# A change to a kernel

A Trainium2 kernel in raw Bass. Each change is traced through the code before it is run; then its result is given, and at the end why.

## The inputs

From the reference program:

~~~python
kernel_name = 'mk_prb_d2_jaxref_r8_741ee9'
~~~

The reference program's inputs, by name, type and shape:

~~~text
L0_attn_x: float32 [4, 1024, 128]
L0_attn_wq: float32 [128, 128]
L0_attn_bq: float32 [128]
L0_attn_wk: float32 [128, 128]
L0_attn_bk: float32 [128]
L0_attn_wv: float32 [128, 128]
L0_attn_bv: float32 [128]
L0_attn_wo: float32 [128, 128]
L0_attn_bo: float32 [128]
L0_ffn_router_w: float32 [7, 128]
L0_ffn_routing_bias: float32 [7]
L0_ffn_sw1: float32 [352, 128]
L0_ffn_sw2: float32 [128, 352]
L0_ffn_sw3: float32 [352, 128]
L0_ffn_ew1: float32 [7, 352, 128]
L0_ffn_ew2: float32 [7, 128, 352]
L0_ffn_ew3: float32 [7, 352, 128]
L1_attn_w_in: float32 [384, 128]
L1_attn_b_in: float32 [384]
L1_attn_w_out: float32 [128, 128]
L1_attn_b_out: float32 [128]
L1_ffn_theta: float32 [128, 128]
L1_ffn_phi: float32 [128, 128]
L1_ffn_theta_noise: float32 [128, 128]
L1_ffn_phi_noise: float32 [128, 128]
~~~

## The kernel

This version passes the check below. Parts that the changes do not touch are left out, as marked.

~~~python
from contextlib import ExitStack
import concourse.bass as bass
import numpy as np
from concourse import mybir
F32 = mybir.dt.float32
BF16 = mybir.dt.bfloat16
I32 = mybir.dt.int32
U32 = mybir.dt.uint32
ALU = mybir.AluOpType
ACT = mybir.ActivationFunctionType
AX = mybir.AxisListType.X
P = 128
B, N, D = 4, 1024, 128
H = 16
HD = D // H
NT = N // P
HEADS = B * H
GROUP = 4
GROUPS = HEADS // GROUP
PER_BATCH = H // GROUP
E, I = 7, 352
# ... lines 22 to 29 left out
SIDES = [slice(0, 64), slice(64, 128)]
# ... lines 31 to 58 left out
TWO_PI = [6.28125, 0.0019350051879882812, 3.0199159819e-07]
MAGIC = 12582912.0
HALVES = [slice(0, 512), slice(512, 1024)]
def bcast(ap, axis, n):
    return ap.unsqueeze(axis).to_broadcast([*ap.shape[:axis], n, *ap.shape[axis:]])
class Chain:
    def __init__(self, eng, sem, base=0):
        self.eng, self.sem, self.count = eng, sem, base
    def step(self, instruction):
        instruction.then_inc(self.sem, 1)
        self.count += 1
    def wait(self):
        self.eng.wait_ge(self.sem, self.count)
class Order:
    def __init__(self, full, free, tiles):
        self.full, self.free, self.tiles = full, free, tiles
        self.made, self.turn, self.slot, self.of = 0, [0] * len(free), 0, {}
    def again(self):
        new = Order(self.full, self.free, self.tiles)
        new.made, new.turn, new.slot, new.of = self.made, list(self.turn), self.slot, dict(self.of)
        return new
    def begin(self, pe, key, slot=None):
# ... lines 81 to 84 left out
        self.of[key] = (self.made, slot, self.turn[slot])
        self.made, self.turn[slot] = self.made + 1, self.turn[slot] + 1
        return self.tiles[slot]
    def filled(self, eng, key):
        made, slot, _ = self.of[key]
        eng.wait_ge(self.full, made + 1)
        return self.tiles[slot]
    def release(self, key):
        return self.free[self.of[key][1]]
    def emptied(self, eng, key):
        _, slot, turn = self.of[key]
        eng.wait_ge(self.free[slot], turn + 1)
    def all_free(self, eng):
        for slot, turn in enumerate(self.turn):
            if turn:
                eng.wait_ge(self.free[slot], turn)
def build(nc, d):
    with ExitStack() as ctx, ExitStack() as scores_ctx, ExitStack() as room:
        left = lambda n, s, t=F32: ctx.enter_context(nc.sbuf_tensor(n, s, t))
        right = lambda n, s, t=F32: room.enter_context(nc.sbuf_tensor(n, s, t, side="right"))
        sem = lambda n: nc.alloc_semaphore(name=n)
# ... lines 106 to 118 left out
        flag, within, counted_in = left("flag", [1, 1], I32), left("within", [P, 4]), left("counted_in", [1, 1])
        columns = left("columns", [P, 6])
        ones_col, power, bq0s, mcol, top, neg = (columns[:, i:i + 1] for i in range(6))
# ... lines 122 to 127 left out
        zeros = attg[:, :, :].rearrange("p t w -> p (t w)")
        scores = lambda n, s, t=F32: scores_ctx.enter_context(nc.sbuf_tensor(n, s, t))
        S = [scores(f"scores{i}", [P, CH * N]) for i in range(GROUP - 1)]
        with ExitStack() as own:
            setup = lambda n, s, t=F32: own.enter_context(nc.sbuf_tensor(n, s, t))
            ang, noise, turns = (setup(n, [P, 2, D]) for n in ("ang", "noise", "turns"))
# ... lines 134 to 139 left out
        with ExitStack() as own:
            late_room = lambda n, s, t=F32: own.enter_context(nc.sbuf_tensor(n, s, t))
            EX = [late_room(f"exp{i}", [P, 2, N]) for i in range(NT // 2)]
            X = [None] + [late_room(f"X{b}", [P, NT, D]) for b in range(1, B)]
# ... lines 144 to 146 left out
        early = packed("early", right)
        x0 = [right(f"x0_{i}", [P, NT, D]) for i in range(2)]
        xt0, qf0, kf0 = right("xt0", [P, N]), right("qf0", [P, N]), right("kf0", [P, N])
        qp0, kp0 = right("qp0", [P, 3, N], BF16), right("kp0", [P, 3, N], BF16)
        sq, sk = right("sq", [P, N]), right("sk", [P, N])
        sums, sump = right("sums", [64, N]), right("sump", [64, 3, N], BF16)
# ... lines 153 to 173 left out
        psum = lambda c, n, s: c.enter_context(nc.psum_tensor(n, s, F32))
        ring = [psum(ctx, f"ring{i}", [P, N]) for i in range(RING)]
        with ExitStack() as own:
            pvb = [psum(own, f"pvb{i}", [P, 512]) for i in range(2)]
        with ExitStack() as own:
            aux = psum(own, "aux", [P, N])
        angles_in, early_in, fixed_in, limit_in, rows_in, cs_stored = (
            sem(n) for n in ("angles_in", "early_in", "fixed_in", "limit_in", "rows_in", "cs_stored"))
        reduced, trig_done, filled_const, ones_made, ones_stored, places_clear, zeroed, scaled = (
            sem(n) for n in ("reduced", "trig_done", "filled_const", "ones_made", "ones_stored", "places_clear",
                             "zeroed", "scaled"))
        dve_steps, held, flag_ready = sem("dve_steps"), sem("held"), sem("flag_ready")
        pool_steps = sem("pool_steps")
        ring_full = sem("ring_full")
        ring_free = [sem(f"ring_free{i}") for i in range(RING + 1)]
        x_in, x_half = [sem(f"x_in{i}") for i in range(2)], sem("x_half")
        xg_stored = [sem(f"xg_stored{i}") for i in range(2)]
# ... lines 191 to 199 stand in the diff
        val_in = [sem(f"val_in{i}") for i in range(GROUP)]
        root_done, exp_done, pv_done, ot_ready, turned, rden_ready, att_ready, att_out = (
            sem(n) for n in ("root_done", "exp_done", "pv_done", "ot_ready", "turned", "rden_ready", "att_ready",
                             "att_out"))
        router_in, clipped, odds_ready, chosen, routed, tok_in, placed = (
            sem("r_" + n) for n in ("router_in", "clipped", "odds_ready", "chosen", "routed", "tok_in", "placed"))
        w_in, w_rest, xj_in, h1_done, gate_done, tanh_done, part_done, hid_done, y_out, y_stored = (
            sem("j_" + n) for n in ("w_in", "w_rest", "xj_in", "h1_done", "gate_done", "tanh_done", "part_done",
                                    "hid_done", "y_out", "y_stored"))
        late_in, X_in, at_in, ysh_in, yro_in = (sem("b_" + n) for n in ("late_in", "X_in", "at_in", "ysh_in", "yro_in"))
        based, att_added, shared_added, routed_added, var1, std1, xn1_ready, biased = (
            sem("b_" + n) for n in ("based", "att_added", "shared_added", "routed_added", "var", "std", "xn", "biased"))
        q_split1, k_split1, q_stored1, k_stored1, v1_out, mixed, mag_half = (
            sem("b_" + n) for n in ("q_split", "k_split", "q_stored", "k_stored", "v", "mixed", "mag_half"))
        zeroed1, exp1_done, summed, inv_done, w_done, weighed = (
            sem("a1_" + n) for n in ("zeroed", "exp", "summed", "inv", "w", "weighed"))
        stk1_in = [sem(f"stk1_in{i}") for i in range(GROUP)]
        mag_root, mag_added, f_added, out_done = (sem("f_" + n) for n in ("mag_root", "mag_added", "added", "out"))
        g_in, g_s, g_copied, g_root, g_max, g_exp, g_turn, g_pt, g_pv, g_rd, g_att, g_out, g_slot = (
            sem("g_" + n) for n in ("in", "s", "copied", "root", "max", "exp", "turn", "pt", "pv", "rd", "att",
                                    "out", "slot"))
        g1_in, g1_s, g1_max, g1_neg, g1_exp, g1_free = (
            sem("g1_" + n) for n in ("in", "s", "max", "neg", "exp", "free"))
        Q, K = 0, 1
        first_order = Order(ring_full, ring_free, [*(r[:] for r in ring), aux[:]])
# ... lines 225 to 230 left out
        def load_first_tokens(sp):
            for i, done in enumerate((x_in[0], x_half)):
                sp.dma_start(x0[0][:, 4 * i:4 * i + 4, :], rows_of("x", i * 4 * P, 4 * P)).then_inc(done, 16)
# ... lines 234 to 236 left out
        def store_stack(sp, layer, side, parts, b, done, lo=0, hi=P):
            dst = d[f"stack{layer}"][b * D + lo:b * D + hi]
            for part in range(3):
                n, r = 3 - part, PAIRS.index((0, part))
                src = bcast(parts[lo:hi, part, :], 1, n) if side == Q else parts[lo:hi, 0:n, :]
                sp.dma_start(dst[:, r:r + n, side, :], src).then_inc(done, 16)
        def store_sums(sp, b, done, lo=0, hi=H):
            sum_rows = d["sums0"][b * H + lo:b * H + hi]
            sp.dma_start(sum_rows[:, 0:3, 0, :], sump[lo:hi, :, :]).then_inc(done, 16)
            sp.dma_start(sum_rows[:, 3:6, 1, :], sump[32 + lo:32 + hi, :, :]).then_inc(done, 16)
        def store_prepared(sp, o, b):
            lo = GROUP if b == 0 else 0
            sp.wait_ge(q_split, b + 1)
            store_stack(sp, 0, Q, qp0, b, q_stored, lo * HD)
            o.emptied(sp, ("v0", b))
# ... lines 252 to 254 left out
            store_stack(sp, 0, K, kp0, b, k_stored, lo * HD)
        def store_prepared_sums(sp, b):
            sp.wait_ge(sump_ready, b + 1)
            store_sums(sp, b, sum_stored, GROUP if b == 0 else 0)
        def wait_prepared(sp, b):
            sp.wait_ge(q_stored, 48 * (b + 1))
            sp.wait_ge(k_stored, 48 * (b + 1))
            sp.wait_ge(sum_stored, 32 * (b + 1))
            sp.wait_ge(v_stored, 16 * (b + 1))
        def pe_turn0(pe, o, b):
            tile = o.begin(pe, ("turn0", b))
# ... lines 266 to 271 stand in the diff
            o.emptied(pe, ("turn0", b))
            for cols in HALVES:
                mm = nc.tensor.matmul(tile[:, cols], early["w" + name + "0"], xt0[:, cols], start=True, stop=True)
            mm.then_inc(ring_full, 1)
        def pe_value0(pe, o, b):
            tile = o.begin(pe, ("v0", b))
            for t in range(NT):
                mm = nc.tensor.matmul(tile[:, t * P:(t + 1) * P], xt0[:, t * P:(t + 1) * P], early["wv0"],
                                      start=True, stop=True)
            mm.then_inc(ring_full, 1)
        def pe_route0(pe, o, b):
            tile = o.begin(pe, ("route0", b))
            for t in range(NT):
                mm = nc.tensor.matmul(tile[:, t * 8:t * 8 + E], xt0[:, t * P:(t + 1) * P], early["rw"],
                                      start=True, stop=True)
            mm.then_inc(ring_full, 1)
        def pe_sums0(pe, o, b):
            tile = o.begin(pe, ("sums0", b))
# ... lines 290 to 301 stand in the diff
                if b:
                    dve.wait_ge(xn_ready, NT * b)
            if t == 4 and b == 0:
                dve.wait_ge(x_half, 16)
            st = nc.vector.bn_stats(stats[:, t, :], x0[b % 2][:, t, :])
# ... lines 307 to 315 left out
        def pool_deviation(pool, n, ready, done):
            pool.wait_ge(ready, n + 1)
            nc.gpsimd.tensor_tensor(rstd[:], mv[:, :, 1], power.to_broadcast([P, NT]), ALU.pow).then_inc(done, 1)
        def normalise0(eng, which, b):
            eng.wait_ge(std_ready, b + 1)
            for t in range(NT):
                which.tensor_scalar(x0[b % 2][:, t, :], x0[b % 2][:, t, :], mv[:, t, 0:1], rstd[:, t:t + 1],
                                    ALU.subtract, ALU.mult).then_inc(xn_ready, 1)
        def dve_keep_turned0(dve, o, b):
            tile = o.filled(dve, ("turn0", b))
            nc.vector.tensor_copy(xt0[:], tile).then_inc(o.release(("turn0", b)), 1)
# ... lines 327 to 333 stand in the diff
            nc.vector.tensor_scalar(kf0[:], tile, early["bk0"], None, ALU.add).then_inc(o.release(("k0", b)), 1)
        def dve_keep_v0(dve, o, b):
            tile = o.filled(dve, ("v0", b))
            dve.wait_ge(v_stored, 16 * b) if b else dve.wait_ge(filled_const, 3)
            for t in range(NT):
                va = nc.vector.tensor_tensor(vt[:, :, t, 0:HD], tile[:, t * P:(t + 1) * P].rearrange("p (h e) -> p h e", e=HD),
                                             early["bv0"].rearrange("p (h e) -> p h e", e=HD), ALU.add)
            va.then_inc(o.release(("v0", b)), 1)
        def dve_keep_route0(dve, o, b):
            tile = o.filled(dve, ("route0", b))
            nc.vector.tensor_tensor(LG[:, b * NT:(b + 1) * NT, :], tile[:, 0:64].rearrange("p (t e) -> p t e", e=8)[:, :, 0:E],
                                    bcast(fixed["rb"], 1, NT), ALU.add).then_inc(o.release(("route0", b)), 1)
        def dve_keep_sums0(dve, o, b):
            tile = o.filled(dve, ("sums0", b))
            dve.wait_ge(sump_ready, b)
            nc.vector.tensor_copy(sums[:], tile[0:64, :]).then_inc(o.release(("sums0", b)), 1)
        def pool_split0(pool, chain, f, parts, done):
            chain.step(nc.gpsimd.tensor_copy(parts[:, 0, :], f))
            chain.wait()
            chain.step(nc.gpsimd.tensor_tensor(f, f, parts[:, 0, :], ALU.subtract))
            chain.wait()
# ... lines 355 to 368 stand in the diff
            nc.gpsimd.tensor_tensor(sq[:], qf0[:], qf0[:], ALU.mult)
            o.emptied(pool, ("k0", b))
            nc.gpsimd.tensor_tensor(sk[:], kf0[:], kf0[:], ALU.mult).then_inc(sq_ready, 1)
            pool.wait_ge(q_stored, 48 * b)
            pool_split0(pool, chain, qf0[:], qp0, q_split)
            pool.wait_ge(k_stored, 48 * b)
            pool_split0(pool, chain, kf0[:], kp0, k_split)
        def pool_sums0(pool, o, chain, b):
            o.emptied(pool, ("sums0", b))
            pool.wait_ge(sum_stored, 32 * b)
            pool_split0(pool, chain, sums[:], sump, sump_ready)
# ... lines 380 to 430 stand in the diff
            slot = place % 2
            if j == 0:
                pe.wait_ge(stk_in[slot], 64 * (2 * group + place // 2 + 1))
            tile = o.begin(pe, ("qk", group, place, j))
            for side, cols in zip(SIDES, HALVES):
                mm = nc.tensor.matmul(tile[:, cols], stk0[slot][side, K, j * P:(j + 1) * P], stk0[slot][side, Q, cols],
                                      start=True, stop=True)
            mm.then_inc(ring_full, 1)
        def pe_values0(pe, group, place, j):
            if j == 0:
# ... lines 441 to 445 left out
                else:
                    pe.wait_ge(filled_const, 2)
                pe.wait_ge(exp_done, GROUP * group + place + 1)
            for c in range(4):
                mm = nc.tensor.matmul(pvb[place % 2][32 * c:32 * c + VW, 0:256], val[place][:, j, :],
# ... lines 451 to 453 left out
        def pe_turn_out0(pe, group, place):
            pe.wait_ge(ot_ready, GROUP * group + place + 1)
            for t in range(2):
                mm = nc.tensor.transpose(pvb[place % 2][:, 256 + t * P:256 + (t + 1) * P],
                                         ot[:, t * P:(t + 1) * P], ident)
            mm.then_inc(turned, 1)
        def dve_keep_distances(dve, o, group, place, j):
# ... lines 461 to 463 left out
            elif place == GROUP - 1 and j == 0:
                dve.wait_ge(cs_stored, 16)
                dve.wait_ge(ones_stored, 32)
            nc.vector.tensor_scalar(S[place][:, j * N:(j + 1) * N], tile, 1e-12, None,
                                    ALU.max).then_inc(o.release(("qk", group, place, j)), 1)
        def dve_take_out(dve, group, place):
            dve.wait_ge(pv_done, CHG * group + (place + 1) * CH)
            nc.vector.tensor_copy(ot[:], pvb[place % 2][:, 0:256]).then_inc(ot_ready, 1)
        def dve_divide(dve, group, place):
# ... lines 473 to 476 left out
            nc.vector.reciprocal(rden[:, place, :], t[:, :, HD]).then_inc(rden_ready, 1)
            dve.wait_ge(rden_ready, GROUP * group + place + 1)
            nc.vector.tensor_tensor(attg[:, :, place * HD:(place + 1) * HD], t[:, :, 0:HD],
                                    bcast(rden[:, place, :], 2, HD), ALU.mult).then_inc(att_ready, 1)
# ... lines 481 to 494 left out
        def act_exp0(act, group, place):
            act.wait_ge(root_done, GROUP * group + place + 1)
            nc.scalar.activation(S[place][:], S[place][:], ACT.Exp, scale=-1.0).then_inc(exp_done, 1)
        def clear_places(sp):
            sp.wait_ge(filled_const, 1)
# ... lines 500 to 521 left out
        def act_odds(act):
            act.wait_ge(clipped, 1)
            nc.scalar.activation(pr, LG[:, :, :], ACT.Exp, scale=-1.0).then_inc(odds_ready, 1)
        def pe_rank(pe, o):
# ... lines 526 to 530 left out
            nc.tensor.matmul(tile[:, 512:512 + TOK * E], all_ones, one_hot, start=True, stop=True).then_inc(ring_full, 1)
# ... lines 532 to 573 left out
        def dve_keep_ranks(dve, o):
# ... lines 575 to 578 left out
            nc.vector.tensor_copy(run[0], counts).then_inc(o.release(("rank", 0)), 1)
# ... lines 580 to 666 left out
        def pe_tokens(pe, o, v):
# ... lines 668 to 671 left out
            mm.then_inc(ring_full, 1)
        def pe_up(pe, o, v, e):
# ... lines 674 to 678 left out
            for j in range(JOBS):
# ... lines 680 to 684 left out
                mm.then_inc(ring_full, 1)
        def pe_hidden(pe, o, v, i):
# ... lines 687 to 692 left out
            mm.then_inc(ring_full, 1)
        def pe_down(pe, o, v, e):
# ... lines 695 to 702 left out
            mm.then_inc(ring_full, 1)
        def dve_keep_tokens(dve, o, v):
            tile = o.filled(dve, ("tokens", v))
            nc.vector.tensor_copy(xjt[:], tile[:, 0:JOBS * P]).then_inc(o.release(("tokens", v)), 1)
        def dve_keep_up(dve, o, v):
            for j in range(JOBS):
# ... lines 709 to 711 left out
                nc.vector.tensor_tensor(gate[:, j, :], h1[:, j, :], tile[:, 512:512 + I],
                                        ALU.mult).then_inc(o.release(("up", v, j)), 1)
        def act_tanh(act, o, v):
            o.emptied(act, ("up", v, JOBS - 1))
            nc.scalar.activation(h1, h1, ACT.Tanh, scale=0.5).then_inc(tanh_done, 1)
        def pool_hidden(pool, v):
            n = v - FIRST_JOBS + 1
            pool.wait_ge(tanh_done, n)
            nc.gpsimd.tensor_tensor(h1, h1, gate[:, :, :], ALU.mult).then_inc(part_done, 1)
            pool.wait_ge(part_done, n)
            nc.gpsimd.tensor_tensor(gate[:, :, :], gate[:, :, :], h1, ALU.add).then_inc(hid_done, 1)
        def dve_keep_hidden(dve, o, v, i):
            tile = o.filled(dve, ("hidden", v, i))
            pair = slice(2 * i, min(2 * i + 2, JOBS))
            nc.vector.tensor_copy(ht[:, pair, :], tile.rearrange("p (j w) -> p j w", w=512)[:, 0:pair.stop - pair.start, 0:3 * P]
                                  ).then_inc(o.release(("hidden", v, i)), 1)
        def dve_keep_down(dve, o, v):
            tile = o.filled(dve, ("down", v))
            dve.wait_ge(y_stored, 16 * (v - FIRST_JOBS))
            nc.vector.tensor_copy(yj[:, :, :], tile[:, 0:JOBS * P].rearrange("p (j c) -> p j c", c=D)
                                  ).then_inc(o.release(("down", v)), 1)
# ... lines 733 to 855 left out
        def dve_split_k1(dve, o, chain, b, i):
# ... lines 857 to 866 left out
            if i == 3:
                nc.vector.tensor_tensor(kp1[:, 2, :], kf1, kp1[:, 1, :], ALU.subtract).then_inc(k_split1, 1)
        def pe_value1(pe, o, b, slot):
# ... lines 870 to 875 left out
            mm.then_inc(ring_full, 1)
            yield
        def dve_keep_v1(dve, o, b):
            tile = o.filled(dve, ("v1", b))
            nc.vector.tensor_tensor(V1[b][:, :, :], tile.rearrange("p (t c) -> p t c", c=D),
                                    bcast(late["bv1"], 1, NT), ALU.add).then_inc(o.release(("v1", b)), 1)
        def pe_mix(pe, o, b, i, slot):
# ... lines 883 to 888 left out
            mm.then_inc(ring_full, 1)
            yield
        def dve_square_mix(dve, o, b, i):
            tile = o.filled(dve, ("mix", b, i))
            dve.wait_ge(mag_half, 2 * b + i)
            parts = tile.rearrange("p (t a c) -> p t a c", a=2, c=D)
            nc.vector.tensor_copy(ri, parts).then_inc(o.release(("mix", b, i)), 1)
# ... lines 896 to 910 left out
        def load_stack1(sp, n, done):
            sp.dma_start(stk1[n % GROUP][0:SUM_ROW], d["stack1"][n * HD:(n + 1) * HD].rearrange("e r s t -> (e r) s t")
                         ).then_inc(done, 16)
# ... lines 914 to 918 left out
        def pe_scores1(pe, o, n, i):
# ... lines 920 to 922 left out
            scores1(tile, n % GROUP, i).then_inc(ring_full, 1)
        def act_exp1(act, o, n, i):
# ... lines 925 to 930 left out
            if sum_by_act(n, i):
                if n >= 2 * GROUP:
                    act.wait_ge(w_done, n // GROUP - 1)
                nc.scalar.activation(EX[i // 2][:, i % 2, :], tile, ACT.Exp, scale=SCALE1,
                                     accum_out=den[n // GROUP % 2][:, n % GROUP, i:i + 1]
                                     ).then_inc(o.release(("qk1", n, i)), 1)
            else:
                nc.scalar.activation(EX[i // 2][:, i % 2, :], tile, ACT.Exp, scale=SCALE1
                                     ).then_inc(o.release(("qk1", n, i)), 1)
# ... lines 940 to 947 left out
        def dve_weigh(dve, u, sums_ready, count):
            side, b = u % 2, u // PER_BATCH
            dve.wait_ge(sums_ready, count)
            nc.vector.reciprocal(wsum[side][:], den[side][:]).then_inc(inv_done, 1)
            dve.wait_ge(inv_done, u + 1)
            nc.vector.tensor_tensor(wsum[side][:], wsum[side][:], den[side][:], ALU.mult).then_inc(w_done, 1)
# ... lines 954 to 959 left out
        def pe_turn_end(pe, o, b, slot):
# ... lines 961 to 966 left out
            mm.then_inc(ring_full, 1)
            yield
        def dve_keep_end(dve, o, b):
            tile = o.filled(dve, ("fturn", b))
            nc.vector.tensor_copy(fatt[:], tile).then_inc(o.release(("fturn", b)), 1)
        def pe_project_end(pe, o, b, slot):
# ... lines 973 to 979 left out
            mm.then_inc(ring_full, 1)
            yield
        def dve_add_end(dve, o, b):
            tile = o.filled(dve, ("fwo", b))
            dve.wait_ge(biased, b + 1)
            nc.vector.tensor_tensor(X[b][:, :, :], X[b][:, :, :], tile.rearrange("p (t c) -> p t c", c=D),
                                    ALU.add).then_inc(o.release(("fwo", b)), 1)
        def pe_turn_last(pe, o, half, slot):
# ... lines 988 to 992 left out
            mm.then_inc(ring_full, 1)
        def dve_keep_last(dve, o, half):
            tile = o.filled(dve, ("fturn", B - 1, half))
            nc.vector.tensor_copy(fatt[:, HALVES[half]], tile[:, 0:512]).then_inc(o.release(("fturn", B - 1, half)), 1)
        def pe_project_last(pe, o, half):
# ... lines 998 to 1002 left out
            mm.then_inc(ring_full, 1)
        def dve_add_last(dve, o, half):
            tile = o.filled(dve, ("fwo", B - 1, half))
            tokens_of = X[B - 1][:, 4 * half:4 * half + 4, :]
            nc.vector.tensor_tensor(tokens_of, tokens_of, tile[:, 0:512].rearrange("p (t c) -> p t c", c=D), ALU.add
                                    ).then_inc(o.release(("fwo", B - 1, half)), 1)
# ... lines 1009 to 1026 left out
        def general0(eng, which):
# ... lines 1028 to 1031 left out
            with eng.Fori(0, GROUPS) as u:
                with eng.Fori(0, GROUP) as h:
                    n = u * GROUP + h
                    if which == "sp":
                        eng.wait_ge(g_att, NT * n + 1)
                        eng.wait_ge(zeroed, 2)
# ... lines 1038 to 1043 left out
                    if which == "pool":
                        eng.wait_ge(g_att, NT * (n + 1) + 1)
                        eng.dma_start(d["att0"][bass.ds(u, 1), :, bass.ds(h * HD, HD)]
                                      .rearrange("o (t p) w -> p (o t) w", p=P),
                                      attg[:, :, 0:HD]).then_inc(g_out, 16)
                        eng.wait_ge(g_out, 16 * (n + 1))
                        eng.sem_inc(g_slot, 1)
                    for i in range(NT) if which in ("pe", "act", "dve") else ():
# ... lines 1052 to 1070 left out
                        if which == "dve":
# ... lines 1072 to 1075 left out
                            nc.vector.tensor_reduce(mcol, S[0][:, 0:N], axis=AX, op=ALU.min).then_inc(g_max, 1)
# ... lines 1077 to 1079 left out
                            nc.vector.reciprocal(rden[:, 0, 0:1], pvb[0][:, HD:VW]).then_inc(g_rd, 1)
# ... lines 1081 to 1083 left out
                            nc.vector.tensor_scalar(attg[:, i, 0:HD], pvb[0][:, 0:HD], rden[:, 0, 0:1], None,
                                                    ALU.mult).then_inc(g_att, 1)
                        if which == "act":
# ... lines 1087 to 1089 left out
                            nc.scalar.activation(S[0][:, 0:N], S[0][:, 0:N], ACT.Exp, bias=mcol,
                                                 scale=-1.0).then_inc(g_exp, 1)
        def general1(eng, which, u):
            for h in range(GROUP):
# ... lines 1094 to 1099 left out
                for i in range(NT):
# ... lines 1101 to 1107 left out
                    if which == "dve":
                        eng.wait_ge(g1_s, k + 1)
                        nc.vector.tensor_reduce(top, ring[0][:], axis=AX, op=ALU.max).then_inc(g1_max, 1)
                        eng.wait_ge(g1_max, k + 1)
                        nc.vector.tensor_scalar(neg, top, -SCALE1, None, ALU.mult).then_inc(g1_neg, 1)
# ... lines 1113 to 1149 left out
        def count_turns(pool, steps):
            pool.wait_ge(angles_in, 64)
            steps.step(nc.gpsimd.tensor_tensor(ang[:, :, :], ang[:, :, :], noise[:, :, :], ALU.add))
            steps.wait()
            for i, quarter in ((0, 0.25), (1, 0.0)):
                steps.step(nc.gpsimd.tensor_scalar(turns[:, i, :], ang[:, i, :],
                                                   float(1 / (2 * np.pi)), quarter, ALU.mult, ALU.add))
            steps.wait()
# ... lines 1158 to 1170 stand in the diff
                                    ).then_inc(reduced, 1)
        orders = []
        block = ctx.enter_context(nc.Block())
# ... lines 1174 to 1194 stand in the diff
            def general(pe):
                o = general_order
                for b in range(1, B):
                    pe_turn0(pe, o, b)
                    for name in "qk":
                        pe_project0(pe, o, b, name)
# ... lines 1201 to 1226 left out
            def fast(pe):
# ... lines 1228 to 1276 left out
                for b in range(B):
                    for s in range(H * NT):
# ... lines 1279 to 1291 left out
                        if b + 1 < B:
# ... lines 1293 to 1318 left out
                            for i, start in enumerate(MIX_AT):
# ... lines 1320 to 1332 left out
        def _(sp):
            load_first_tokens(sp)
            sp.dma_start(fixed["full"][:], d["fixed_full"]).then_inc(fixed_in, 16)
            load_tokens(sp, first_order, 1)
            sp.wait_ge(ones_made, 1)
            for side, row in ((0, 0), (1, 3)):
                sp.dma_start(d["sums0"][:, row:row + 3, 1 - side, :],
# ... lines 1340 to 1352 stand in the diff
                clear_places(sp)
                for b in range(1, B):
                    if b > 1:
                        load_tokens(sp, o, b)
                    store_tokens(sp, b)
# ... lines 1358 to 1360 left out
                sp.wait_ge(ones_stored, 32)
# ... lines 1362 to 1387 left out
                sp.wait_ge(out_done, 16 * B)
            def fast(sp):
                o = fast_order
                def stack(n):
                    if n == GROUP or n % H == 0 and n:
# ... lines 1393 to 1403 stand in the diff
                    for place in range(GROUP):
                        o.filled(sp, ("qk", r, place, CH - 1))
                        n = r * GROUP + place
                        if n + 2 < HEADS:
                            stack(n + 2)
# ... lines 1409 to 1453 left out
                for n in range(HEADS):
# ... lines 1455 to 1464 left out
                    o.filled(sp, ("qk1", n, NT - 1))
# ... lines 1466 to 1472 left out
                for half in range(2):
                    o.emptied(sp, ("fwo", B - 1, half))
# ... lines 1475 to 1477 left out
        @block.scalar
        def _(act):
            act.dma_start(early["full"][:], d["early_full"]).then_inc(early_in, 16)
            act.dma_start(limit["full"][:], d["limit_full"]).then_inc(limit_in, 16)
            for i, (a, b) in enumerate((("theta", "theta_noise"), ("phi", "phi_noise"))):
# ... lines 1483 to 1490 stand in the diff
                                     ).then_inc(trig_done, 1)
            def general(act):
                sines(act)
                general0(act, "act")
                act_odds(act)
                for v in range(FIRST_JOBS, LAST_JOBS + 1):
                    act_tanh(act, general_order, v)
                act_magnitudes(act)
                for u in range(GROUPS):
# ... lines 1500 to 1510 stand in the diff
                        act_root(act, o, r, place) if r else act_first_root(act, o, place)
                    for place in range(GROUP):
                        if place == 2:
                            if r == FIRST_JOBS - 1:
# ... lines 1515 to 1525 left out
        def _(pool):
            rows = early["rows"]
# ... lines 1528 to 1531 left out
            nc.gpsimd.memset(ones_rows[:], 1.0).then_inc(ones_made, 1)
            for i in range(2):
                nc.gpsimd.memset(stk0[i][:].rearrange("r s t -> r (s t)").bitcast(F32), 0.0).then_inc(zeroed, 1)
            pool.wait_ge(pool_steps, 1)
# ... lines 1536 to 1541 stand in the diff
            def store_sines(pool):
                pool.wait_ge(trig_done, 1)
                pool.dma_start(d["cs"], cs0[:]).then_inc(cs_stored, 16)
            def general(pool):
                o, chain = general_order, Chain(pool, pool_steps, 1)
# ... lines 1547 to 1615 left out
        def _(dve):
            chain = Chain(dve, dve_steps)
            nc.vector.memset(ones_col, 1.0)
            nc.vector.memset(expert[:], 0)
            nc.vector.memset(zeros, 0.0).then_inc(filled_const, 1)
            for i in range(2):
                nc.vector.memset(pvb[i][:], 0.0)
            nc.vector.memset(vt[:].rearrange("p h t w -> p (h t) w")[:, :, HD], 1.0).then_inc(filled_const, 2)
            def measure0(chain, b):
                for t in range(NT):
                    dve_stats0(dve, chain, b, t)
                dve_variance(dve, chain, var_ready)
            dve.wait_ge(early_in, 16)
            dve.wait_ge(limit_in, 16)
            for i, biases in enumerate((early["full"][:, -2:], limit["full"][:, -2:])):
# ... lines 1631 to 1642 stand in the diff
            nc.vector.tensor_copy(masked[:], tile[:, 0:4 * P]).then_inc(first_order.release(("gram", 0)), 1)
            first_order.emptied(dve, ("gram", 0))
            chain.step(nc.vector.scalar_tensor_tensor(out=masked[:], in0=masked[:], scalar=-1.0, in1=masked[:],
                                                      op0=ALU.mult, op1=ALU.max))
            chain.wait()
            for i in range(4):
                piece = masked[:, i * P:(i + 1) * P]
                g = nc.vector.scalar_tensor_tensor(out=piece, in0=piece, scalar=1.0, in1=limit["heads"],
                                                   op0=ALU.mult, op1=ALU.mult, accum_out=row_sums[:, i:i + 1])
            chain.step(g)
            chain.wait()
            chain.step(nc.vector.tensor_tensor(row_sums[:], row_sums[:], bias_part[:], ALU.add))
            chain.wait()
            for layer in range(2):
                cols = slice(2 * layer, 2 * layer + 2)
# ... lines 1658 to 1665 stand in the diff
            chain.wait()
            nc.vector.tensor_copy(flag[:], counted_in[:]).then_inc(flag_ready, 1)
            dve_first(dve, first_order, chain)
            done = chain.count
            def finish_first(chain):
                dve.wait_ge(rows_in, 32)
                dve_keep_v0(dve, first_order, 0)
                dve_keep_route0(dve, first_order, 0)
# ... lines 1674 to 1699 left out
            def general(dve):
# ... lines 1701 to 1708 left out
                dve.wait_ge(ones_stored, 32)
# ... lines 1710 to 1830 left out
def kernel(L0_attn_x, L0_attn_wq, L0_attn_bq, L0_attn_wk, L0_attn_bk, L0_attn_wv, L0_attn_bv,
# ... lines 1832 to 1879 left out
    for layer in "01":
        d["stack" + layer] = nc.dram_tensor("stack" + layer, (HEADS * HD, len(PAIRS), 2, N), BF16,
                                            kind="Internal").ap()
    d["sums0"] = nc.dram_tensor("sum_rows0", (HEADS, 6, 2, N), BF16, kind="Internal").ap()
# ... lines 1884 to 1892 left out
~~~

## The check

Each version is built for the chip and then run in the instruction-level simulator with its race detector on. The run must end, and the outputs must be finite and agree with the reference within bounds. A version can fail by a data race, a semaphore race, a deadlock, NaN or inf, wrong values, a read of memory that it has not written, or a refusal by the build. The simulator fills memory that was never written with NaN and refuses most reads of bytes that still belong to an earlier tile.

## Change 1, to the kernel above

~~~diff
--- before.py
+++ after.py
@@ -191,9 +191,10 @@
         var_ready, std_ready, xn_ready = (sem(n) for n in ("var_ready", "std_ready", "xn_ready"))
         sq_ready, q_split, k_split, sump_ready = (
             sem(n) for n in ("sq_ready", "q_split", "k_split", "sump_ready"))
-        root_first, q_ready, k_ready, sk_ready, qr_ready, q_half, first_stored, ang_steps = (
-            sem(n) for n in ("root_first", "q_ready", "k_ready", "sk_ready", "qr_ready", "q_half", "first_stored",
-                             "ang_steps"))
+        root_first, gram_half, turn_half, q_ready, squares, q_half, k_half, sum_head, sum_half = (
+            sem(n) for n in ("root_first", "gram_half", "turn_half", "q_ready", "squares", "q_half", "k_half",
+                             "sum_head", "sum_half"))
+        first_q, first_k, first_sums, ang_steps = (sem(n) for n in ("first_q", "first_k", "first_sums", "ang_steps"))
         q_stored, k_stored, sum_stored, v_stored = (
             sem(n) for n in ("q_stored", "k_stored", "sum_stored", "v_stored"))
         stk_in = [sem(f"stk_in{i}") for i in range(2)]
@@ -266,6 +267,8 @@
             for t in range(NT):
                 pe.wait_ge(xn_ready, NT * b + t + 1)
                 mm = nc.tensor.transpose(tile[:, t * P:(t + 1) * P], x0[b % 2][:, t, :], ident)
+                if b == 0 and t == 3:
+                    mm.then_inc(turn_half, 1)
             mm.then_inc(ring_full, 1)
         def pe_project0(pe, o, b, name):
             tile = o.begin(pe, (name + "0", b))
@@ -290,12 +293,18 @@
             if b:
                 pe.wait_ge(sq_ready, b)
             else:
-                o.emptied(pe, ("q0", 0))
-                pe.wait_ge(sk_ready, 1)
+                pe.wait_ge(squares, 1)
             for cols in HALVES:
                 nc.tensor.matmul(tile[0:32, cols], early["blk"][:, 0:32], sq[:, cols], start=True, stop=True)
+            if b == 0:
+                pe_busy(2)
+                pe.wait_ge(squares, 2)
+            for cols in HALVES:
                 mm = nc.tensor.matmul(tile[32:64, cols], early["blk"][:, 32:64], sk[:, cols], start=True, stop=True)
             mm.then_inc(ring_full, 1)
+        def pe_busy(n):
+            for _ in range(n):
+                nc.tensor.matmul(pvb[0][:, 0:256], zeros[:, 0:P], zeros, start=True, stop=True)
         def dve_stats0(dve, chain, b, t):
             if t == 0:
                 dve.wait_ge(x_in[b % 2], 16 * (b // 2 + 1))
@@ -327,7 +336,7 @@
         def dve_keep_q0(dve, o, b):
             tile = o.filled(dve, ("q0", b))
             dve.wait_ge(q_split, b)
-            nc.vector.tensor_scalar(qf0[:], tile, -2.0, bq0s, ALU.mult, ALU.add).then_inc(o.release(("q0", b)), 1)
+            nc.vector.tensor_scalar(qf0[:], tile, bq0s, None, ALU.add).then_inc(o.release(("q0", b)), 1)
         def dve_keep_k0(dve, o, b):
             tile = o.filled(dve, ("k0", b))
             dve.wait_ge(k_split, b)
@@ -355,14 +364,6 @@
             chain.step(nc.gpsimd.tensor_copy(parts[:, 1, :], f))
             chain.wait()
             nc.gpsimd.tensor_tensor(parts[:, 2, :], f, parts[:, 1, :], ALU.subtract).then_inc(done, 1)
-        def dve_split(dve, chain, f, parts, done):
-            chain.step(nc.vector.tensor_copy(parts[:, 0, :], f))
-            chain.wait()
-            chain.step(nc.vector.tensor_tensor(f, f, parts[:, 0, :], ALU.subtract))
-            chain.wait()
-            chain.step(nc.vector.tensor_copy(parts[:, 1, :], f))
-            chain.wait()
-            nc.vector.tensor_tensor(parts[:, 2, :], f, parts[:, 1, :], ALU.subtract).then_inc(done, 1)
         def pool_qk0(pool, o, chain, b):
             o.emptied(pool, ("sums0", b - 1))
             o.emptied(pool, ("q0", b))
@@ -380,51 +381,72 @@
         def act_first(act, o):
             act.wait_ge(var_ready, 1)
             nc.scalar.activation(rstd[:], mv[:, :, 1], ACT.Sqrt).then_inc(root_first, 1)
-            tile = o.filled(act, ("turn0", 0))
-            for cols in HALVES:
-                cp = nc.scalar.activation(xt0[:, cols], tile[:, cols], ACT.Copy)
-            cp.then_inc(o.release(("turn0", 0)), 1)
+            act.wait_ge(turn_half, 1)
+            tile = o.tiles[o.of[("turn0", 0)][1]]
+            nc.scalar.activation(xt0[:, HALVES[0]], tile[:, HALVES[0]], ACT.Copy)
+            o.filled(act, ("turn0", 0))
+            nc.scalar.activation(xt0[:, HALVES[1]], tile[:, HALVES[1]], ACT.Copy
+                                 ).then_inc(o.release(("turn0", 0)), 1)
             act.wait_ge(scaled, 1)
             tile = o.filled(act, ("q0", 0))
-            nc.scalar.activation(qf0[:], tile, ACT.Identity, bias=bq0s, scale=-2.0)
-            nc.scalar.activation(qp0[:, 0, :], tile, ACT.Identity, bias=bq0s, scale=-2.0).then_inc(q_ready, 1)
-            nc.scalar.activation(sq[:], tile, ACT.Square, bias=bq0s, scale=-2.0).then_inc(o.release(("q0", 0)), 1)
-            act.wait_ge(k_ready, 1)
-            nc.scalar.activation(sk[:], kf0[:], ACT.Square).then_inc(sk_ready, 1)
-            act.wait_ge(qr_ready, 1)
+            nc.scalar.activation(qp0[:, 0, :], tile, ACT.Identity, bias=bq0s).then_inc(q_ready, 1)
+            nc.scalar.activation(sq[:], tile, ACT.Square, bias=bq0s).then_inc(squares, 1)
+            tile = o.filled(act, ("k0", 0))
+            nc.scalar.activation(sk[:], tile, ACT.Square, bias=early["bk0"]).then_inc(squares, 1)
+            o.emptied(act, ("q0", 0))
             nc.scalar.activation(qp0[:, 1, :], qf0[:], ACT.Copy).then_inc(q_half, 1)
             tile = o.filled(act, ("sums0", 0))
-            nc.scalar.activation(sump[:, 0, :], tile[0:64, :], ACT.Copy)
-            nc.scalar.activation(sums[:], tile[0:64, :], ACT.Copy).then_inc(o.release(("sums0", 0)), 1)
+            nc.scalar.activation(sump[:, 0, :], tile[0:64, :], ACT.Copy).then_inc(sum_head, 1)
+            o.emptied(act, ("k0", 0))
+            nc.scalar.activation(kp0[:, 1, :], kf0[:], ACT.Copy).then_inc(k_half, 1)
+            o.emptied(act, ("sums0", 0))
+            nc.scalar.activation(sump[:, 1, :], sums[:], ACT.Copy).then_inc(sum_half, 1)
         def pool_first(pool):
-            pool.wait_ge(q_ready, 1)
-            nc.gpsimd.tensor_tensor(qf0[:], qf0[:], qp0[:, 0, :], ALU.subtract).then_inc(qr_ready, 1)
             pool.wait_ge(q_half, 1)
             nc.gpsimd.tensor_tensor(qp0[:, 2, :], qf0[:], qp0[:, 1, :], ALU.subtract).then_inc(q_split, 1)
+            pool.wait_ge(q_split, 1)
+            store_stack(pool, 0, Q, qp0, 0, first_q, 0, GROUP * HD)
+        def dve_first_q(dve, o):
+            tile = o.filled(dve, ("q0", 0))
+            dve.wait_ge(q_ready, 1)
+            nc.vector.scalar_tensor_tensor(out=qf0[:], in0=tile, scalar=bq0s, in1=qp0[:, 0, :],
+                                           op0=ALU.add, op1=ALU.subtract).then_inc(o.release(("q0", 0)), 1)
         def dve_first(dve, o, chain):
             tile = o.filled(dve, ("k0", 0))
-            nc.vector.tensor_scalar(kf0[:], tile, early["bk0"], None, ALU.add).then_inc(k_ready, 1)
-            nc.vector.tensor_scalar(kp0[:, 0, :], tile, early["bk0"], None, ALU.add).then_inc(o.release(("k0", 0)), 1)
-            o.emptied(dve, ("k0", 0))
-            dve.wait_ge(sk_ready, 1)
-            chain.step(nc.vector.tensor_tensor(kf0[:], kf0[:], kp0[:, 0, :], ALU.subtract))
-            chain.wait()
-            chain.step(nc.vector.tensor_copy(kp0[:, 1, :], kf0[:]))
-            chain.wait()
+            chain.step(nc.vector.tensor_scalar(kp0[:, 0, :], tile, early["bk0"], None, ALU.add))
+            chain.wait()
+            dve.wait_ge(squares, 2)
+            nc.vector.scalar_tensor_tensor(out=kf0[:], in0=tile, scalar=early["bk0"], in1=kp0[:, 0, :],
+                                           op0=ALU.add, op1=ALU.subtract).then_inc(o.release(("k0", 0)), 1)
+            tile = o.filled(dve, ("sums0", 0))
+            dve.wait_ge(sum_head, 1)
+            nc.vector.tensor_tensor(sums[:], tile[0:64, :], sump[:, 0, :], ALU.subtract
+                                    ).then_inc(o.release(("sums0", 0)), 1)
+            dve.wait_ge(k_half, 1)
             nc.vector.tensor_tensor(kp0[:, 2, :], kf0[:], kp0[:, 1, :], ALU.subtract).then_inc(k_split, 1)
-            o.emptied(dve, ("sums0", 0))
-            chain.step(nc.vector.tensor_tensor(sums[:], sums[:], sump[:, 0, :], ALU.subtract))
-            chain.wait()
-            chain.step(nc.vector.tensor_copy(sump[:, 1, :], sums[:]))
-            chain.wait()
+            dve.wait_ge(sum_half, 1)
             nc.vector.tensor_tensor(sump[:, 2, :], sums[:], sump[:, 1, :], ALU.subtract).then_inc(sump_ready, 1)
         def load_stack0(sp, n, slot, done):
             for side in SIDES:
                 load_half_stack0(sp, n, side, slot, done)
         def load_half_stack0(eng, n, side, slot, done):
+            load_parts0(eng, n, side, slot, done)
+            load_sums0(eng, n, side, slot, done)
+        def load_parts0(eng, n, side, slot, done):
             eng.dma_start(stk0[slot][side.start:side.start + SUM_ROW],
                           d["stack0"][n * HD:(n + 1) * HD].rearrange("e r s t -> (e r) s t")).then_inc(done, 16)
+        def load_sums0(eng, n, side, slot, done):
             eng.dma_start(stk0[slot][side.start + SUM_ROW:side.start + ROWS], d["sums0"][n]).then_inc(done, 16)
+        def load_first_stack(eng, n):
+            eng.wait_ge(zeroed, 2)
+            eng.wait_ge(first_q, 48)
+            eng.wait_ge(first_k, 48)
+            for side in SIDES:
+                load_parts0(eng, n, side, n, stk_in[n])
+            eng.wait_ge(ones_stored, 32)
+            eng.wait_ge(first_sums, 32)
+            for side in SIDES:
+                load_sums0(eng, n, side, n, stk_in[n])
         def load_values(sp, n, place):
             sp.dma_start(val[place][:], d["v0"][n].rearrange("p (j w) -> p j w", w=VW)).then_inc(val_in[place], 16)
         def pe_scores0(pe, o, group, place, j):
@@ -1158,13 +1180,13 @@
             steps.step(nc.gpsimd.tensor_scalar(turns[:, :, :], turns[:, :, :], MAGIC, None, ALU.add))
             steps.wait()
             steps.step(nc.gpsimd.tensor_scalar(turns[:, :, :], turns[:, :, :], MAGIC, None, ALU.subtract))
+        def take_turns(pool, steps, size):
+            steps.step(nc.gpsimd.tensor_scalar(noise[:, :, :], turns[:, :, :], -size, None, ALU.mult))
+            steps.wait()
+            steps.step(nc.gpsimd.tensor_tensor(ang[:, :, :], ang[:, :, :], noise[:, :, :], ALU.add))
+            steps.wait()
         def reduce_angles(pool, steps):
-            steps.wait()
-            for size in TWO_PI:
-                steps.step(nc.gpsimd.tensor_scalar(noise[:, :, :], turns[:, :, :], -size, None, ALU.mult))
-                steps.wait()
-                steps.step(nc.gpsimd.tensor_tensor(ang[:, :, :], ang[:, :, :], noise[:, :, :], ALU.add))
-                steps.wait()
+            take_turns(pool, steps, TWO_PI[2])
             steps.step(nc.gpsimd.tensor_scalar(ang[:, 0, :], ang[:, 0, :], float(np.pi / 2), None, ALU.add))
             steps.wait()
             nc.gpsimd.tensor_scalar(ang[:, :, :], ang[:, :, :], 3.1415925, -3.1415925, ALU.min, ALU.max
@@ -1174,21 +1196,29 @@
         @block.tensor
         def _(pe):
             o = first_order
+            pe.wait_ge(filled_const, 3)
+            pe_busy(3)
             pe.wait_ge(early_in, 16)
             tile = o.begin(pe, ("gram", 0))
             for i, w in enumerate((early["wq0"], early["wk0"], limit["gq1"], limit["gk1"])):
                 if i == 2:
                     pe.wait_ge(limit_in, 16)
-                nc.tensor.matmul(tile[:, i * P:(i + 1) * P], w, w, start=True, stop=True)
+                mm = nc.tensor.matmul(tile[:, i * P:(i + 1) * P], w, w, start=True, stop=True)
+                if i == 1:
+                    mm.then_inc(gram_half, 1)
             pe.wait_ge(held, 1)
             nc.tensor.matmul(tile[:, 512:516], limit["heads"], sizes[:], start=True, stop=True).then_inc(ring_full, 1)
+            pe_busy(5)
             pe.wait_ge(fixed_in, 16)
             pe_turn0(pe, o, 0)
+            pe_busy(1)
+            pe.wait_ge(scaled, 1)
             pe_project0(pe, o, 0, "q")
+            pe_project0(pe, o, 0, "k")
             tile = o.begin(pe, ("count", 0), AUX)
             pe.wait_ge(held, 2)
-            nc.tensor.matmul(tile[0:1, 0:4], ones_col, within[:], start=True, stop=True).then_inc(ring_full, 1)
-            pe_project0(pe, o, 0, "k")
+            nc.tensor.matmul(tile[0:1, 512:516], ones_col, within[:], start=True, stop=True).then_inc(ring_full, 1)
+            pe_busy(1)
             pe_sums0(pe, o, 0)
             pe_value0(pe, o, 0)
             pe_route0(pe, o, 0)
@@ -1340,13 +1370,15 @@
                              ones_rows[:].rearrange("n (r t) -> n r t", r=3)).then_inc(ones_stored, 16)
             def store_first(sp):
                 sp.wait_ge(k_split, 1)
-                store_stack(sp, 0, K, kp0, 0, first_stored, 0, GROUP * HD)
+                store_stack(sp, 0, K, kp0, 0, first_k, 0, GROUP * HD)
                 sp.wait_ge(sump_ready, 1)
-                store_sums(sp, 0, first_stored, 0, GROUP)
+                store_sums(sp, 0, first_sums, 0, GROUP)
             def general(sp):
                 o = general_order
                 store_first(sp)
-                sp.wait_ge(first_stored, 128)
+                sp.wait_ge(first_q, 48)
+                sp.wait_ge(first_k, 48)
+                sp.wait_ge(first_sums, 32)
                 store_tokens(sp, 0)
                 store_prepared(sp, o, 0)
                 store_prepared_sums(sp, 0)
@@ -1393,11 +1425,7 @@
                         wait_prepared(sp, n // H)
                     load_stack0(sp, n, n % 2, stk_in[n % 2])
                 store_first(sp)
-                sp.wait_ge(zeroed, 2)
-                sp.wait_ge(ones_stored, 32)
-                sp.wait_ge(first_stored, 128)
-                for n in range(2):
-                    load_half_stack0(sp, n, SIDES[0], n, stk_in[n])
+                load_first_stack(sp, 0)
                 store_prepared(sp, o, 0)
                 store_prepared_sums(sp, 0)
                 for r in range(GROUPS):
@@ -1483,8 +1511,6 @@
                 act.dma_start(ang[:, i, :], d[a]).then_inc(angles_in, 16)
                 act.dma_start(noise[:, i, :], d[b]).then_inc(angles_in, 16)
             act_first(act, first_order)
-            act.wait_ge(q_split, 1)
-            store_stack(act, 0, Q, qp0, 0, first_stored, 0, GROUP * HD)
             def sines(act):
                 act.wait_ge(reduced, 1)
                 nc.scalar.activation(cs0[:].rearrange("p (a c) -> p a c", a=2), ang[:, :, :], ACT.Sin
@@ -1500,11 +1526,7 @@
                     general1(act, "act", u)
             def fast(act):
                 o = fast_order
-                act.wait_ge(zeroed, 2)
-                act.wait_ge(ones_stored, 32)
-                act.wait_ge(first_stored, 128)
-                for n in range(2):
-                    load_half_stack0(act, n, SIDES[1], n, stk_in[n])
+                load_first_stack(act, 1)
                 sines(act)
                 for r in range(GROUPS):
                     for place in range(GROUP):
@@ -1536,6 +1558,9 @@
             pool.wait_ge(xn_ready, NT)
             angle_chain = Chain(pool, ang_steps)
             count_turns(pool, angle_chain)
+            angle_chain.wait()
+            for size in TWO_PI[:2]:
+                take_turns(pool, angle_chain, size)
             pool_first(pool)
             pool.wait_ge(sump_ready, 1)
             reduce_angles(pool, angle_chain)
@@ -1631,12 +1656,13 @@
                 size = nc.vector.scalar_tensor_tensor(out=sizes[:, 2 * i:2 * i + 2], in0=biases, scalar=-1.0, in1=biases,
                                                       op0=ALU.mult, op1=ALU.max)
             size.then_inc(held, 1)
+            dve.wait_ge(gram_half, 1)
+            nc.vector.tensor_scalar(early["wq0"], early["wq0"], -2.0, None, ALU.mult)
+            nc.vector.tensor_scalar(bq0s, early["bq0"], -2.0, None, ALU.mult).then_inc(scaled, 1)
             measure0(chain, 0)
             dve.wait_ge(root_first, 1)
             nc.vector.reciprocal(rstd[:], rstd[:]).then_inc(std_ready, 1)
             normalise0(dve, nc.vector, 0)
-            dve.wait_ge(early_in, 16)
-            nc.vector.tensor_scalar(bq0s, early["bq0"], -2.0, None, ALU.mult).then_inc(scaled, 1)
             tile = first_order.filled(dve, ("gram", 0))
             nc.vector.scalar_tensor_tensor(out=bias_part[:], in0=tile[:, 512:516], scalar=1.0 / 16.0, in1=sizes[:],
                                            op0=ALU.mult, op1=ALU.mult)
@@ -1658,8 +1684,9 @@
                 fits = nc.vector.tensor_scalar(within[:, cols], row_sums[:, cols], GRAM, LIMITS[layer], ALU.mult,
                                                ALU.is_le)
             fits.then_inc(held, 1)
+            dve_first_q(dve, first_order)
             tile = first_order.filled(dve, ("count", 0))
-            nc.vector.tensor_reduce(counted_in[:], tile[0:1, 0:4], axis=AX, op=ALU.add
+            nc.vector.tensor_reduce(counted_in[:], tile[0:1, 512:516], axis=AX, op=ALU.add
                                     ).then_inc(first_order.release(("count", 0)), 1)
             first_order.emptied(dve, ("count", 0))
             chain.step(nc.vector.tensor_scalar(counted_in[:], counted_in[:], 4.0 * P - 0.5, None, ALU.is_lt))
~~~

### Trace

1. The diff, in order.
   - Semaphores: `k_ready, sk_ready, qr_ready, first_stored` go. `gram_half, turn_half, squares, k_half, sum_head, sum_half, first_q, first_k, first_sums` come.
   - `pe_turn0`: `turn_half` after t == 3 when b == 0.
   - `pe_sums0`: waits `squares` 1, then 2. `pe_busy` writes `pvb[0][:, 0:256]` from `zeros`.
   - `dve_keep_q0` loses its -2; `dve_split` goes.
   - `act_first`, `pool_first`, `dve_first_q`, `dve_first`: first-batch splits redistributed over `qp0, kp0, sump, qf0, kf0, sums, sq, sk`.
   - `load_first_stack`: one slot for SP, one for ACT.
   - Angles: `take_turns` split out.
   - PE prologue: filler matmuls, `scaled` wait, k0 before count, count moved to aux columns 512:516.
   - SP, ACT, Pool, DVE prologues: store semaphores and `wq0` scaling in place.

2. Filler matmuls. `attg` receives HD = 8 columns per place for 4 places and 8 tiles, so `zeros` is 8*32 = 256 wide and matches `pvb[0][:, 0:256]`. Does PE read or write before the memsets? `pe.wait_ge(filled_const, 3)`: `zeros` adds 1 and the vt memset adds 2, after the pvb memsets in the DVE queue. The value 3 covers all of them. Every filler comes before a later `ring_full` increment on PE, so later `attg` writers, which depend on PE results, come afterwards. The result is 0*0, so unused pvb rows stay 0.

3. pvb and aux are allocated in successive `own` stacks, so they share two banks: `pvb[0]` is aux columns 0:512 and `pvb[1]` is 512:1024. Can a filler hit the bank from which DVE reads the count? Count is written to and read from `tile[0:1, 512:516]`, the second bank, while fillers use the first. The PE write of `pvb[0]` and the DVE read are in different banks. Closed by the moved columns on both sides.

4. Ring order. The slots are gram 0, turn0 1, q0 2, k0 0, count AUX, sums0 1, v0 2, route0 0, if the omitted body of `begin` rotates. `ring_full` runs 1 to 8 in PE order, each key incrementing once, fillers not at all. Moving count behind k0 swaps only their `made` numbers, which `filled` recomputes.

5. `turn_half`. Transposes 0 to 3 fill columns 0:512, one bank; 4 to 7 fill the next. ACT reads `HALVES[0]` after `turn_half` while PE writes the other bank. It then waits `o.filled` for the second half and releases. `o.of` already holds the key because the tensor block is traced first, as for the other `filled` calls. PE reads `xt0` only after `o.emptied(pe, ("turn0", b))`. Closed.

6. Scaling of `wq0`. Old readers: gram matmul 0 reads `wq0`, matmul 1 increments `gram_half`. DVE waits for it, writes `wq0` and then `bq0s`, with `scaled` on the second. PE waits `scaled` 1 before q0, and ACT waits it before using the bias. Is -2 applied exactly once everywhere? q0 = -2Wx, bias -2bq; `act_first` has no scale, and `dve_keep_q0` for b ≥ 1 only adds `bq0s`. The layer 0 biases measured in `sizes` come from `early["full"]`, whose bias columns are untouched. Correct.

7. q split.
   - ACT writes `qp0[:, 0]` (`q_ready`), then `sq` (`squares` = 1). DVE waits `q_ready` and writes `qf0` = (tile + bq0s) - head, then releases q0.
   - The release does not cover ACT's Square read of the q0 tile. Can v0, which reuses slot 2, overwrite it? PE passes `pe.wait_ge(squares, 1)` in `pe_sums0` before `pe_value0`, so the Square is over. Closed.
   - ACT writes part 1 after `emptied q0`. Pool writes part 2 after `q_half`, and part 0 is earlier on ACT, so `q_split` covers all three.

8. k split and squares. DVE writes the k head and waits on its chain and on `squares` 2, so ACT's read of the k0 tile precedes the release and route0's write. `kf0` goes to ACT through `emptied k0`; `k_half` returns; part 2 raises `k_split`. `sk` is written before `squares` 2, which PE awaits before rows 32:64. Both increments come from ACT in queue order, so neither wait can be met by the wrong one.

9. Shared reads of PSUM. After `q_ready`, DVE reads the q0 tile while ACT may still run Square on the same banks. DVE's k head and ACT's `sk` likewise read k0 with no order between them. The Trainium skill's page on PSUM says that two engines on one bank and quadrant collide on hardware, reads against reads included. The bytes are only read, so no read-write race exists. Whether the simulator reports read against read is not shown in the kernel. This remains a risk, not a proven failure.

10. sums. ACT writes the sump head (`sum_head`) and reads the tile no more. DVE writes `sums` and releases; ACT writes part 1 after that release; DVE writes part 2 after `sum_half`. The STT and tensor_tensor forms have one PSUM input each, start partitions 0 and [P, 1] fp32 scalars. Legal.

11. Cycle check.
    - DVE: gram_half, gram, held 2, q0, count, k head, squares 2, sums0, k_half, sum_half.
    - PE: gram needs held 1; k0 needs the gram release; count needs held 2; sums0 needs squares 2.
    - ACT: q0, k0, `emptied q0`, sums0, `emptied k0`, `emptied sums0`.
    - DVE's sum_head wait needs ACT past `emptied q0`, which DVE gave earlier; ACT's `k_half` needs the k0 release, given before DVE waits for sums0. No loop.

12. First stores. Pool waits its own `q_split`, then issues three DMAs: `first_q` = 48. SP gives `first_k` = 48 and `first_sums` = 32. May batch 1 overwrite `qp0` under the Pool store? Pool waits `q_stored` 48, which needs SP's `store_prepared`, issued after `eng.wait_ge(first_q, 48)` in `load_first_stack` or in `general`. Closed on both paths, for kp0 and sump too.

13. First loads. Each engine issues 2 sides * 2 DMAs = 64 on `stk_in[n]`, the value PE awaits in its slot. Parts wait `zeroed` and the two part stores; sums rows wait `ones_stored` 32 and `first_sums` 32. SP's later stack(3) follows the filled qk of place 1, hence PE's wait of 64.

14. Angles. `angle_chain.wait()` stands before sizes 0 and 1, each step is followed by a wait, and `reduce_angles` applies size 2. The order and values are as before. In between, Pool waits for `q_half`, its own `q_split` and `sump_ready`.

15. Batch 1 reuse. `dve_keep_q0` waits `q_split` 1, after ACT and Pool read `qf0`; k waits `k_split`, after ACT's `kf0` read; sums waits `sump_ready`, after `sum_half`. Pool writes `sq` and `sk` only after sums0 of batch 0 was emptied.

16. Forecast: the printed lines order every write, and the counts agree. The riskiest new access is the double read of q0: its overwrite is closed by `pe.wait_ge(squares, 1)`, and only a read-read bank report could still fail it, as a race. A pass is the likelier result.

Verdict before the run: it passes the check (chance of passing: 80 in 100).

### Result

The version failed with a data race.

~~~text
PsumBankConflict: PSUM bank conflict (core 0): DVE READ(ring2) and the earlier Activation READ(ring2) both use PSUM bank 4, partitions 0-31, and nothing orders them: the earlier instruction is Activation instruction #11 and engine DVE is only synchronized with Activation instructions through #10.
Prior Instruction I-14811 : ACT Activation out=[dt.float32@sq_set:[[1024, 128], [1, 1024]]] in=[dt.float32@ring2_set:[[1024, 128], [1, 1024]], dt.float32@columns_set+2:[[6, 128], [1, 1]], 1, 0] func=ActivationFunctionType.Square  update:S[squares]++1
Current Instruction I-18843 : DVE TensorScalarPtr wait:S[q_ready]>=1 out=[dt.float32@qf0_set:[[1024, 128], [1, 1024]]] in=[dt.float32@ring2_set:[[1024, 128], [1, 1024]], dt.float32@columns_set+2:[[6, 128], [1, 1]], dt.bfloat16@qp0_set:[[3072, 128], [1, 1024]]] op0=AluOpType.add reverse0=False op1=AluOpType.subtract reverse1=False apply_transpose=False is_tensor_scalar_addr=False is_scalar_tensor_tensor=True is_tensor_tensor_scan=False negate_second_output=False  update:S[ring_free2]++1
~~~

## Trying a fix

Step 9 found this read pair but left it as a risk: DVE's `qf0` read of ring2, bank 4, waits only `q_ready` (Activation #10), not Square (#11). DVE needs `squares` 1. Its k-head read of ring0 has the same slip and needs `squares` 2 first.

~~~diff
--- before.py
+++ after.py
@@ -410,11 +410,12 @@
             tile = o.filled(dve, ("q0", 0))
             dve.wait_ge(q_ready, 1)
+            dve.wait_ge(squares, 1)
             nc.vector.scalar_tensor_tensor(out=qf0[:], in0=tile, scalar=bq0s, in1=qp0[:, 0, :],
                                            op0=ALU.add, op1=ALU.subtract).then_inc(o.release(("q0", 0)), 1)
         def dve_first(dve, o, chain):
             tile = o.filled(dve, ("k0", 0))
+            dve.wait_ge(squares, 2)
             chain.step(nc.vector.tensor_scalar(kp0[:, 0, :], tile, early["bk0"], None, ALU.add))
             chain.wait()
-            dve.wait_ge(squares, 2)
             nc.vector.scalar_tensor_tensor(out=kf0[:], in0=tile, scalar=early["bk0"], in1=kp0[:, 0, :],
                                            op0=ALU.add, op1=ALU.subtract).then_inc(o.release(("k0", 0)), 1)
~~~

Both DVE reads now follow ACT's last read of the same tile. `squares` rises on ACT alone, in order, and neither increment needs the release that DVE now gives later: k0 needs only gram's release, already given. So no loop and no semaphore race should arise. The remaining risk is a second conflict in left-out lines that the first error hid; a pass is likely. Chance of passing: 83 in 100.

The patched version passed the check.

The run confirms that the patched version has the order the check wants; it was not run on a chip. The k0 hunk was not tested alone, and "ring0" there rests on left-out lines of `begin`. The patch cures the fault by giving up the overlap of DVE's remainder and k head with ACT's Square of the same tile; as these whole-tile instructions stand, the bank rule forbids that overlap. The wait for `squares` 1 already implies `q_ready` 1, so by the code DVE's wait for `q_ready` could go; that was not run. The rest of the change stays.

## Why change 1 failed

The rule, which the check applies and the Trainium skill's PSUM page gives, is that two engines on one PSUM bank and quadrant must be ordered, reads against reads included. Before the change each tile of the first batch had one reading engine: ACT read q0 and sums0, while DVE read k0 and ACT squared `kf0` from SBUF. A chip would be harmed where the reads overlap: the page measured ScalarE-read with VectorE-read raising `PSUM_COLLISION` and mostly returning wrong data.

The trace in hindsight. Step 9 found both pairs and cited the PSUM rule, then discounted them: "Whether the simulator reports read against read is not shown in the kernel." It set the lack of a read-write race against the cited page, which includes reads against reads, and so called a breach of the rule only a risk. Step 16 then carried a certain lack of order as a small risk.

Of ACT's Square reads, steps 7 and 8 asked only whether PE could overwrite the tile under them. `pe.wait_ge(squares, 1)` orders PE's later write, not DVE's read. Step 8's `squares` 2 wait protects the release, but comes after DVE's first read of k0. Step 16's "the printed lines order every write" leaves out what the bank rule covers. The message reports only the q0 pair; that the k0 pair broke the rule too follows from the code.

To carry over. When a change puts two engines on one PSUM bank and quadrant, whether they read or write and whether or not they touch the same bytes, find an order between every pair of their accesses, by one wait or a chain of waits; a semaphore raised by an earlier read on one engine does not cover that engine's next read.
